# Reschedule of a fused attention + MoE kernel: expert slot turns, input statistics taken ahead, expert weight preparation and logits moved within a step

A Trainium2 kernel in raw Bass, reviewed for correctness before it was run.

## The reference

~~~python
import numpy as np
import jax
import jax.numpy as jnp
def _softmax(x, axis=-1):
    return jax.nn.softmax(x, axis=axis)
def _gelu(x):
    return jax.nn.gelu(x, approximate=True)
def _silu(x):
    return jax.nn.silu(x)
def _sigmoid(x):
    return jax.nn.sigmoid(x)
def _layernorm(x, axis=-1, eps=1e-05):
    m = jnp.mean(x, axis=axis, keepdims=True)
    v = jnp.var(x, axis=axis, keepdims=True)
    return (x - m) / jnp.sqrt(v + eps)
def _scatter_add(tgt, idx, src, axis=0):
    return tgt.at[idx].add(src)
def _segment_sum(src, seg, n):
    return jax.ops.segment_sum(src, seg, n)
kernel_name = 'mk_metaformer_d1_conv_nhwc512_r4_fe1062'
def setup_inputs(seed: int=0):
    np.random.seed(seed)
    _w = jnp.asarray
    def _rec_inputs():
        import jax
        import jax.numpy as jnp
        _gk = jax.random.key(seed)
        x = -0.000125 + 0.9999 * jax.random.normal(jax.random.fold_in(_gk, 1), (16, 16, 16, 128), jnp.float32)
        return x
    x = _rec_inputs()
    def _L0_conv_setup():
        import jax, jax.numpy as jnp
        import numpy as np
        B, H, W, C = (16, 16, 16, 128)
        DIM, VDIM = (64, 64)
        key = jax.random.key(seed)
        ks = jax.random.split(key, 5)
        s = 0.02
        return {'x': jax.random.normal(ks[0], (B, H, W, C), jnp.float32), 'Wq': jax.random.normal(ks[1], (C, DIM), jnp.float32) * s, 'bq': jnp.zeros((DIM,), jnp.float32), 'Wk': jax.random.normal(ks[2], (C, VDIM), jnp.float32) * s, 'bk': jnp.zeros((VDIM,), jnp.float32), 'Wv': jax.random.normal(ks[3], (C, VDIM), jnp.float32) * s, 'bv': jnp.zeros((VDIM,), jnp.float32), 'Wr': jax.random.normal(ks[4], (DIM, C), jnp.float32) * s, 'br': jnp.zeros((C,), jnp.float32)}
    _L0_conv_all = _L0_conv_setup()
    _L0_conv_in = {k: v for k, v in _L0_conv_all.items() if k in ('Wq', 'bq', 'Wk', 'bk', 'Wv', 'bv', 'Wr', 'br')}
    del _L0_conv_all
    def _L0_ffn_setup():
        import jax, jax.numpy as jnp
        import numpy as np
        NUM_EXPERTS = 8
        TOP_K = 2
        key = jax.random.key(seed)
        ks = jax.random.split(key, 6)
        B, S, D, F, E = (2, 512, 128, 384, NUM_EXPERTS)
        scale = 0.02
        return {'x': jax.random.normal(ks[0], (B, S, D), dtype=jnp.float32), 'Wg': jax.random.normal(ks[1], (D, E), dtype=jnp.float32) * scale, 'W1': jax.random.normal(ks[2], (E, D, F), dtype=jnp.float32) * scale, 'W2': jax.random.normal(ks[3], (E, F, D), dtype=jnp.float32) * scale, 'W3': jax.random.normal(ks[4], (E, D, F), dtype=jnp.float32) * scale, 'b3': jax.random.normal(ks[5], (E, F), dtype=jnp.float32) * scale}
    _L0_ffn_all = _L0_ffn_setup()
    _L0_ffn_in = {k: v for k, v in _L0_ffn_all.items() if k in ('Wg', 'W1', 'W2', 'W3', 'b3')}
    del _L0_ffn_all
    return {'x': x, 'L0_conv_Wq': _L0_conv_in['Wq'], 'L0_conv_bq': _L0_conv_in['bq'], 'L0_conv_Wk': _L0_conv_in['Wk'], 'L0_conv_bk': _L0_conv_in['bk'], 'L0_conv_Wv': _L0_conv_in['Wv'], 'L0_conv_bv': _L0_conv_in['bv'], 'L0_conv_Wr': _L0_conv_in['Wr'], 'L0_conv_br': _L0_conv_in['br'], 'L0_ffn_Wg': _L0_ffn_in['Wg'], 'L0_ffn_W1': _L0_ffn_in['W1'], 'L0_ffn_W2': _L0_ffn_in['W2'], 'L0_ffn_W3': _L0_ffn_in['W3'], 'L0_ffn_b3': _L0_ffn_in['b3']}
def reference(x, L0_conv_Wq, L0_conv_bq, L0_conv_Wk, L0_conv_bk, L0_conv_Wv, L0_conv_bv, L0_conv_Wr, L0_conv_br, L0_ffn_Wg, L0_ffn_W1, L0_ffn_W2, L0_ffn_W3, L0_ffn_b3):
    import jax
    import jax.numpy as jnp
    def _L0_conv_ref(x, Wq, bq, Wk, bk, Wv, bv, Wr, br):
        import jax, jax.numpy as jnp
        import numpy as np
        B, H, W, C = (16, 16, 16, 128)
        DIM, VDIM = (64, 64)
        b, h, w, c = x.shape
        n = h * w
        q = (x @ Wq + bq).reshape(b, n, -1)
        k = (x @ Wk + bk).reshape(b, n, -1)
        v = (x @ Wv + bv).reshape(b, n, -1)
        attention_maps = jax.nn.softmax(k, axis=1)
        attention_vectors = jax.nn.softmax(v, axis=1)
        global_descriptors = jnp.einsum('bnd,bnv->bvd', q, attention_maps)
        out = jnp.einsum('bvd,bnv->bnd', global_descriptors, attention_vectors)
        out = out.reshape(b, h, w, -1)
        return out @ Wr + br
    def _L0_ffn_ref(x, Wg, W1, W2, W3, b3):
        import jax, jax.numpy as jnp
        import numpy as np
        NUM_EXPERTS = 8
        TOP_K = 2
        logits = jnp.einsum('bsd,de->bse', x, Wg)
        top_logits, top_idx = jax.lax.top_k(logits, TOP_K)
        top_w = jax.nn.softmax(top_logits, axis=-1)
        onehot = jax.nn.one_hot(top_idx, NUM_EXPERTS, dtype=x.dtype)
        C = jnp.sum(onehot * top_w[..., None], axis=-2)
        h = jnp.einsum('bsd,edf->bsef', x, W1)
        g = jnp.einsum('bsd,edf->bsef', x, W3) + b3
        act = jax.nn.silu(h) * g
        out = jnp.einsum('bse,bsef,efd->bsd', C, act, W2)
        return out
    def _gn(v, G=32, eps=1e-05):
        B_, H_, W_, C_ = v.shape
        g = v.reshape(B_, H_, W_, G, C_ // G)
        m = jnp.mean(g, axis=(1, 2, 4), keepdims=True)
        s = jnp.var(g, axis=(1, 2, 4), keepdims=True)
        return ((g - m) / jnp.sqrt(s + eps)).reshape(v.shape)
    def _ln_c(v, eps=1e-06):
        m = jnp.mean(v, axis=-1, keepdims=True)
        s = jnp.var(v, axis=-1, keepdims=True)
        return (v - m) / jnp.sqrt(s + eps)
    def _ln_t(v, eps=1e-05):
        m = jnp.mean(v, axis=-1, keepdims=True)
        s = jnp.var(v, axis=-1, keepdims=True)
        return (v - m) / jnp.sqrt(s + eps)
    def _to_tokens(v):
        B_, H_, W_, C_ = v.shape
        return v.reshape(B_, H_ * W_, C_)
    def _from_tokens(t, like):
        return t.reshape(like.shape)
    x = x + _L0_conv_ref(_ln_c(x), L0_conv_Wq, L0_conv_bq, L0_conv_Wk, L0_conv_bk, L0_conv_Wv, L0_conv_bv, L0_conv_Wr, L0_conv_br)
    t = _to_tokens(x)
    t = t + _L0_ffn_ref(_ln_t(t), L0_ffn_Wg, L0_ffn_W1, L0_ffn_W2, L0_ffn_W3, L0_ffn_b3)
    x = _from_tokens(t, x)
    return x
_drawn_inputs = setup_inputs
def setup_inputs(seed=0):
    import zlib
    import numpy as np
    out = dict(_drawn_inputs(seed))
    spreads = {'L0_conv_bq': (0.0, 0.8),
     'L0_conv_bk': (0.0, 0.8),
     'L0_conv_bv': (0.0, 0.8),
     'L0_conv_br': (0.0, 0.1)}
    factors = {'L0_conv_Wq': 8.0,
     'L0_conv_Wk': 8.0,
     'L0_conv_Wv': 8.0,
     'L0_conv_Wr': 8.0,
     'L0_ffn_Wg': 8.0,
     'L0_ffn_W1': 7.884,
     'L0_ffn_W2': 7.832,
     'L0_ffn_W3': 7.863,
     'L0_ffn_b3': 8.0}
    for name, (base, spread) in spreads.items():
        noise = np.random.default_rng([zlib.crc32(name.encode()), seed]).standard_normal(out[name].shape)
        drawn = base * np.exp(spread * noise) if base else spread * noise
        out[name] = jnp.asarray(drawn.astype(out[name].dtype))
    for name, factor in factors.items():
        out[name] = (out[name] * factor).astype(out[name].dtype)
    return out
~~~

## The kernel before

This version passed the check below.

Parts that the change does not touch are left out, as marked.

~~~python
from contextlib import ExitStack
import concourse.bass as bass
from concourse import mybir
F32 = mybir.dt.float32
F32R = mybir.dt.float32r
BF16 = mybir.dt.bfloat16
I32 = mybir.dt.int32
U32 = mybir.dt.uint32
ALU = mybir.AluOpType
ACT = mybir.ActivationFunctionType
AX = mybir.AxisListType
P = 128
LN_C_EPS = 1e-6
LN_T_EPS = 1e-5
def ds(start, size):
    return slice(start, start + size) if isinstance(start, int) else bass.ds(start, size)
class Step:
    def __init__(self, pair, offset):
        self.pair, self.offset = pair, offset
        self.par = offset % 2
        self.half = pair + offset // 2
        self.n = pair * 2 + offset
    def shift(self, k):
        return Step(self.pair, self.offset + k)
class Slot:
    def __init__(self, n, ring, tiles):
# ... lines 27 to 29 left out
        self.round = n // ring
    def shift(self, k):
        return Slot(self.n + k, self.size, self.tiles)
    def has(self, k):
        return 0 <= self.n + k < self.tiles
def build(nc, x, Wq, bq, Wk, bk, Wv, bv, Wr, br, Wg, W1, W2, W3, b3, out):
    B, H, W, C = x.shape
    TOK = B * H * W
    NT = TOK // P
    DIM = Wq.shape[1]
    VDIM = Wk.shape[1]
    E, _, F = W1.shape
    TPU = 4
    NU = NT // TPU
    IMG = H * W
    K = 2
    KF = F // P
    CE = C + E
    REGION = TOK + P
    NS = (K * TOK + E * (P - 1)) // P
    SPARE = NS - K * TOK // P
    LOADED_FIRST = 3
    TURNS = {4: {k: k - 2 for k in range(1, 8)},
             5: {k: 6 + k for k in range(8)},
             6: {k: 14 + k for k in range(8)},
             7: {k: 22 + k for k in range(8)},
             8: {k: 30 + k for k in range(8)}}
    FIRST_STEP = 4
    FINAL = 38
    PHASES = ((2, 0, 16), (4, 16, 32), (6, 32, 48), (7, 48, NS))
    PADS_BEHIND = 47
    EARLY_PHASE = 1
    EARLY_UNITS = PHASES[EARLY_PHASE][0] + 1
    MOST = max(end - first for _, first, end in PHASES)
    ROW = P + 2
    RING = 16
    RESULTS = 8
    LAST_RING = 4
    DEST, WEIGHT = P, P + 1
    assert IMG == 2 * P and C == P and 2 * DIM == P and 2 * VDIM == P and NU % 2 == 0
    for unit, _, end in PHASES[:-1]:
        assert (unit + 1) * TPU * K * P - E * (P - 1) > (end - 1) * P
    x_tok = x.rearrange("b h w c -> (b h w) c").rearrange("(b p s) c -> p b (s c)", p=P, s=2)
    out_tok = out.rearrange("b h w c -> (b h w) c").rearrange("(b p s) c -> p b (s c)", p=P, s=2)
    sorted_rows = nc.dram_tensor("sorted_rows", [E * REGION + SPARE * P, ROW], F32)
    result_rows = nc.dram_tensor("result_rows", [K * TOK + (E + SPARE) * P, P], F32)
    with ExitStack() as ctx:
        def sb(name, shape, dt=F32):
            return ctx.enter_context(nc.sbuf_tensor(name, shape, dt))
        def sem(name):
            return ctx.enter_context(nc.semaphore(name))
        bank = [ctx.enter_context(nc.psum_tensor(f"bank{i}", [P, 512], F32)) for i in range(8)]
# ... lines 82 to 109 left out
        ones_row = sb("ones_row", [P, P], F32R)
        wq_t = sb("wq_t", [DIM, C])
        wqr = sb("wqr", [P, CE])
        bq_wide = sb("bq_wide", [DIM, P])
        bqr = sb("bqr", [P, CE])
        wg = sb("wg", [P, E])
        wg_mid = sb("wg_mid", [P, E])
        w_down = sb("w_down", [P, E, F])
        w_up = sb("w_up", [P, E, 2, 2, F], F32R)
        x_all = sb("x_all", [P, NT, C])
        x1_all = x_all
        stats = sb("stats", [P, 2, TPU, 6])
        mean_var = sb("mean_var", [P, 2, TPU, 2])
        var_eps = sb("var_eps", [P, 2, TPU])
        log_var = sb("log_var", [P, 2, TPU])
        rough = sb("rough", [P, 2, TPU])
        newton = [sb(f"newton{i}", [P, 2, TPU]) for i in range(2)]
        rstd = sb("rstd", [P, 2, TPU])
        shift = sb("shift", [P, 2, TPU])
        xn = [sb(f"xn{i}", [P, TPU, C]) for i in range(2)]
        xn_t = sb("xn_t", [P, TPU * P])
        neg_max = sb("neg_max", [P, 2])
        exp_bias = sb("exp_bias", [P, 2])
        exps = sb("exps", [P, 2, IMG])
        exp_sum = sb("exp_sum", [P, 2])
# ... lines 135 to 198 left out
        UC = TPU * C
# ... lines 200 to 274 left out
        pool_steps = sem("pool_steps")
        waited_dve = sem("waited_dve")
        waited_pool = sem("waited_pool")
        waited_pe = sem("waited_pe")
# ... lines 279 to 296 left out
        y_sb = sem("y_sb")
        y_out = [sem(f"y_out{i}") for i in range(RING)]
        y_in = [[sem(f"y_in{i}_{k}") for k in range(K)] for i in range(LAST_RING)]
        half_ready = sem("half_ready")
        res_ready = sem("res_ready")
        out_done = sem("out_done")
        POOL_CONSTS = 8
        RANK = 2 * CE
        COUNTS = 2 * CE
        EXPERT_LOADS = 16 * 2
        SCATTERS = K * TPU
        block = ctx.enter_context(nc.Block())
        def at_least(eng, semaphore, value):
            if not (isinstance(value, int) and value <= 0):
                eng.wait_ge(semaphore, value)
        def wait_in_front(eng, own, *waits):
            for semaphore, value in waits:
                eng.wait_ge(semaphore, value)
            eng.sem_inc(own, 1)
        def exists(u):
            return 0 <= u.n < NU
        def has_norms(m):
            return 0 <= m.n < NU + 3
        def mean_var_read(n):
            return [] if isinstance(n, int) and n <= 0 else [(shift_ready, n)]
        def wait_norms(eng, m):
            if exists(m.shift(-1)):
                eng.wait_ge(xn_ready, m.n)
            else:
                at_least(eng, tn_ready, m.n - 3)
        def run_units(iteration):
            for i in range(-3, NU + 1):
                iteration(Step(0, i))
        def slot_of_turn(i, k):
            n = TURNS.get(i.n, {}).get(k)
            return None if n is None else Slot(n, RING, NS)
        def late(s):
            return s.n >= FINAL
        def spare(s):
            return late(s) and (s.n - FINAL) % 2 == 1
        def h_of(s):
            return bank[0 if spare(s) else 5][:, 0:F]
        def g_of(s):
            return bank[1 if spare(s) else 6][:, 0:F]
        def act_t_of(s):
            return bank[2 if spare(s) else 7][:, 0:F]
        def rows_t_of(s):
            return bank[3][:, 0:P] if s.n > FINAL else bank[5][:, F:F + P]
        def experts_of_step(i):
            return {-1: (None, 0), 0: (1, 2), 1: (3, 4), 2: (5, 6), 3: (7, None)}.get(i.n, (None, None))
# ... lines 347 to 357 left out
        def _(sp):
# ... lines 359 to 363 left out
            for dst, src in ((wkv[:, 0:VDIM], Wk), (wkv[:, VDIM:P], Wv),
                             (bkv[0:VDIM, :], bk.unsqueeze(1)), (bkv[VDIM:P, :], bv.unsqueeze(1))):
                sp.dma_start(dst, src).then_inc(kv_in, 16)
            for u in range(1, 4):
                load_x(Step(0, u))
            def load_experts_of(first, last, done):
                sp.dma_start(w_raw[:, first:last, 0, :], W1[first:last].rearrange("e c f -> c e f")).then_inc(done, 16)
                sp.dma_start(w_raw[:, first:last, 1, :], W3[first:last].rearrange("e c f -> c e f")).then_inc(done, 16)
            sp.dma_start(b3_in8[:], b3).then_inc(b3_in, 16)
            load_experts_of(0, LOADED_FIRST, early_in)
            for u in range(4, NU):
                load_x(Step(0, u))
            load_experts_of(LOADED_FIRST, E, late_in)
            for k in range(KF):
                sp.dma_start(w_down[:, :, k * C:(k + 1) * C],
                             W2[:, k * P:(k + 1) * P, :].rearrange("e p d -> p e d")).then_inc(down_in, 16)
            sp.wait_ge(pool_consts, POOL_CONSTS)
            for i in range(SPARE):
                first = E * REGION + i * P
                sp.dma_start(sorted_rows[first:first + P, :], pad_rows[:, E + i, :]).then_inc(pads_in, 16)
            sp.wait_ge(b3_hi_ready, 1)
            sp.wait_ge(b3_lo_ready, 1)
            for e in range(E):
                sp.wait_ge(up_lo_ready, e + 1)
                for half, part in enumerate((b3_hi, b3_lo)):
                    sp.dma_start(w_up[:].bitcast(F32)[P - 1:P, e, 1, half, :],
                                 part[:].bitcast(F32)[e:e + 1, :]).then_inc(b3_rows_in, 16)
            def load_rows(s):
                for p, (unit, first, _) in enumerate(PHASES):
                    if s.n == first:
                        if p == len(PHASES) - 1:
                            sp.wait_ge(pads_in, 16 * (E + SPARE))
                        sp.wait_ge(table_ready, p + 1)
                        wait_scattered(sp, Step(0, unit - 1))
                        wait_scattered(sp, Step(0, unit))
                at_least(sp, y_out[s.ring], s.round * 16)
                row = sp.value_load(slot_row[0:1, s.n:s.n + 1], min_val=0, max_val=E * REGION + (SPARE - 1) * P)
                sp.dma_start(xs[s.ring][:], sorted_rows[ds(row, P), :]).then_inc(xs_in[s.ring], 16)
            for n in range(NS):
                load_rows(Slot(n, RING, NS))
                if n == PADS_BEHIND:
                    sp.wait_ge(count_ready, 1)
                    for e in range(E):
                        pad_region(sp, e)
            def load_results(u, k):
                at_least(sp, y_in[u.ring][k], u.round * 16)
                src = result_rows[ds(u.n * TPU * P + k * TOK, TPU * P), :]
                sp.dma_start(both[:, ds((u.n * K + k) * UC, UC)].rearrange("p (b m) -> p b m", b=2),
                             src.rearrange("(b p s) c -> p b (s c)", p=P, s=2)).then_inc(y_in[u.ring][k], 16)
            def wait_tiles(table):
                for b in range(RING):
                    count = sp.value_load(table[0:1, b:b + 1], min_val=16, max_val=16 * ((NS + RING - 1) // RING))
                    wait_in_front(sp, waited_sp, (y_out[b], count))
            sp.wait_ge(half_table, 1)
            wait_tiles(early_half)
            for u in range(EARLY_UNITS):
                for k in range(K):
                    load_results(Slot(u, LAST_RING, NU), k)
            wait_tiles(first_half)
            for u in range(EARLY_UNITS, NU):
                load_results(Slot(u, LAST_RING, NU), 1)
            for n in range(NS - RING, NS):
                sp.wait_ge(y_out[n % RING], 16 * (n // RING + 1))
            for u in range(EARLY_UNITS, NU):
                load_results(Slot(u, LAST_RING, NU), 0)
        @block.tensor
        def _(pe):
            def transpose_wq():
                pe.wait_ge(proj_in, 16 * 3)
                nc.tensor.transpose(bank[7][0:DIM, 0:P], wq[:], ident[:]).then_inc(wq_t_ps, 1)
            def weights_product():
# ... lines 435 to 494 left out
            def attend(u):
# ... lines 496 to 501 left out
                last.then_inc(attn_ps, 1)
            def logits_of_x(u):
                at_least(pe, x1_ready, u.n - 1)
                at_least(pe, x_logits_sb, u.n)
# ... lines 506 to 509 left out
            def count_rows(p):
                pe.wait_ge(rows_ready, PHASES[p][0] + 1)
                pe.wait_ge(mix_sb, min(PHASES[p][0] + 2, NU))
                nc.tensor.matmul(bank[1][:, COUNTS:COUNTS + E], all_ones[:], seen[:],
                                 start=True, stop=True).then_inc(counts_ps, 1)
            def rank(u):
# ... lines 516 to 527 left out
                last.then_inc(rank_ps, 1)
            def remake_up(e, j):
                if j == 0:
                    pe.wait_ge(early_in if e < LOADED_FIRST else late_in, EXPERT_LOADS)
                    pe.wait_ge(elim_ready, 1)
                    at_least(pe, up_lo_ready, e - 1)
                last = nc.tensor.matmul(up_banks(e)[j][:, 0:F], elim[:], w_raw[:, e, j, :], start=True, stop=True)
                if j == 1:
                    last.then_inc(up_ps, 1)
            def keep_busy(n, o=bank[7]):
                for _ in range(n):
                    nc.tensor.matmul(o[:].rearrange("p (a b) -> p a b", a=4), all_ones[:],
                                     all_ones[:].unsqueeze(1).broadcast_to([P, 4, P]), start=True, stop=True)
            def transpose_rows(s):
                if s.n == FINAL + 1:
                    pe.wait_ge(place_steps, 3 * NU)
                pe.wait_ge(xs_in[s.ring], 16 * s.round + 16)
                nc.tensor.transpose(rows_t_of(s), xs[s.ring][:, 0:P], ident[:]).then_inc(xst_ps, 1)
# ... lines 546 to 551 left out
            def transpose_act(s):
                if s.n == FINAL + 1:
                    pe.wait_ge(x1_ready, NU)
                if s.n > FINAL:
                    pe.wait_ge(act_ready, s.n + 1)
                elif s.n == 0:
                    pe.wait_ge(act_ready, 1)
                else:
                    pe.wait_ge(act_ready, s.n + 1)
                    pe.wait_ge(act_t_ready, s.n)
# ... lines 562 to 565 left out
            def down(s, e):
                if s.n >= FINAL - 1:
                    pe.wait_ge(act_t_ready, s.n + 1)
                at_least(pe, y_sb, s.n)
                for k in range(KF):
                    last = nc.tensor.matmul(bank[4][:, 0:C], act_t[s.par][:, k * P:(k + 1) * P],
                                            w_down[:, ds(e, 1), k * C:(k + 1) * C].rearrange("p a c -> p (a c)"),
                                            start=(k == 0), stop=(k == KF - 1))
                last.then_inc(y_ps, 1)
            experts = {}
            def load_experts(p):
                _, first, end = PHASES[p]
                pe.wait_ge(table_ready, p + 1)
                _, values = nc.values_load_multi_w_load_instructions(
                    slot_expert[0:1, first:end], engines=(mybir.EngineType.PE,), min_val=0, max_val=E - 1,
                    skip_runtime_bounds_check_because="VectorE clamps slot_expert to 0 .. E-1 when it writes it")
                for i in list(experts):
                    if i < first - 6:
                        del experts[i]
                for i, value in enumerate(values):
                    experts[first + i] = value
            def turn(s):
                if s is None:
                    return
                if s.n == -1:
                    pe.wait_ge(up_lo_ready, E)
                    pe.wait_ge(b3_rows_in, 16 * 2 * E)
                    pe.wait_ge(down_in, 16 * KF)
                if s.has(-2):
                    transpose_act(s.shift(-2))
                if s.has(-3):
                    down(s.shift(-3), experts[s.n - 3])
                if s.has(0):
                    pe.wait_ge(xs_lo_ready, s.n + 1)
                if s.has(1):
                    transpose_rows(s.shift(1))
                if s.has(0):
                    if s.n == FINAL + 1:
                        pe.wait_ge(exp_done, NU)
                        pe.wait_ge(count_read, len(PHASES))
                    up(s, 0, experts[s.n])
                    if 0 < s.n <= FINAL:
                        pe.wait_ge(act_ready, s.n)
                    up(s, 1, experts[s.n])
            def iteration(i):
                later, new, old = i.shift(2), i.shift(1), i.shift(-1)
                middle, end = experts_of_step(i)
                _, before = experts_of_step(old)
                turn(slot_of_turn(i, 0))
                if exists(i) and i.n >= FIRST_STEP:
                    transpose_probs(i)
                if exists(old):
                    rank(old)
                for p, (unit, _, _) in enumerate(PHASES[:-1]):
                    if i.n - 2 == unit:
                        load_experts(p)
                turn(slot_of_turn(i, 1))
                if exists(i):
                    weigh_tokens(i)
                if exists(new):
                    logits_of_x(new)
                if i.n == -2:
                    transpose_wq()
                    transpose_wr()
                    mean_of_wg()
                    keep_busy(5, bank[4])
                if middle is not None:
                    at_least(pe, up_lo_ready, middle - 1)
                    keep_busy(4)
                    remake_up(middle, 0)
                turn(slot_of_turn(i, 2))
                if exists(i):
                    mix_channels(i)
                if middle is not None:
                    keep_busy(3)
                    remake_up(middle, 1)
                turn(slot_of_turn(i, 3))
                turn(slot_of_turn(i, 4))
                if exists(i):
                    spread_br(i)
                    attend(i)
                for p, (unit, _, _) in enumerate(PHASES):
                    if old.n == unit:
                        count_rows(p)
                turn(slot_of_turn(i, 5))
                if exists(later):
                    transpose_xn(later)
                if exists(new) and new.n < FIRST_STEP:
                    transpose_probs(new)
                if i.n == -2:
                    keep_busy(3, bank[4])
                if end is not None and i.n >= 0:
                    remake_up(end, 0)
                turn(slot_of_turn(i, 6))
                turn(slot_of_turn(i, 7))
                if exists(later):
                    project_kv(later)
                if i.n == -2:
                    logits_of_weights()
                if i.n == -1:
                    weights_product()
                    remake_up(end, 0)
                if end is not None:
                    remake_up(end, 1)
            pe.wait_ge(dve_consts, 1)
            keep_busy(14)
            pe.wait_ge(pool_consts, POOL_CONSTS)
            pe.wait_ge(kv_in, 16 * 4)
            run_units(iteration)
            for n in range(FINAL, NS + 3):
                if n == PHASES[-1][1]:
                    load_experts(len(PHASES) - 1)
                turn(Slot(n, RING, NS))
        @block.scalar
        def _(act):
# ... lines 681 to 706 left out
            def normalise_x(u):
                act.wait_ge(shift_ready, u.n + 1)
                at_least(act, xk_ps, u.n - 1)
                for t in range(TPU):
# ... lines 711 to 741 left out
            def normalise_t(u):
                act.wait_ge(shift_ready, u.n + 4)
                wait_scattered(act, u.shift(-2))
                for t in range(TPU):
                    last = nc.scalar.activation(
# ... lines 747 to 749 left out
                last.then_inc(tn_ready, 1)
            def round_weights(e):
                act.wait_ge(up_ps, e + 1)
                for j in range(2):
# ... lines 754 to 758 left out
            def rough_rstd(m):
                act.wait_ge(var_ready, m.n + 1)
                at_least(act, shift_ready, m.n)
                nc.scalar.activation(log_var[:], var_eps[:], ACT.Ln).then_inc(log_steps, 1)
                act.wait_ge(log_steps, m.n + 1)
                nc.scalar.activation(rough[:], log_var[:], ACT.Exp, scale=-0.5).then_inc(rough_ready, 1)
# ... lines 765 to 799 left out
            def iteration(i):
# ... lines 801 to 826 left out
                if exists(old):
                    exp_gap(old)
                if i.n >= FIRST_STEP:
                    nc.scalar.preload_act_table_set("silu_and_others")
                turn(slot_of_turn(i, 1))
                if exists(i):
                    copy_xk(i)
                if before is not None:
                    round_weights(before)
                turn(slot_of_turn(i, 2))
                if exists(old):
                    normalise_t(old)
                turn(slot_of_turn(i, 3))
                if i.n >= 0 and exists(later):
                    normalise_x(later)
                turn(slot_of_turn(i, 4))
                if i.n >= 0 and exists(new):
                    normalise_probs(new)
                if middle is not None:
                    round_weights(middle)
                turn(slot_of_turn(i, 5))
                turn(slot_of_turn(i, 6))
                if i.n != -1 and exists(later):
                    copy_xnt(later)
                turn(slot_of_turn(i, 7))
            run_units(iteration)
            for n in range(FINAL, NS + 3):
                turn(Slot(n, RING, NS))
            def store(u, k):
                act.wait_ge(res_ready, u + 1)
                act.dma_start(out_tok[:, u * 2:u * 2 + 2, :],
                              both[:, (u * K + k) * UC:(u * K + k + 1) * UC].rearrange("p (b m) -> p b m", b=2)
                              ).then_inc(out_done, 16)
            for u in range(NU):
                store(u, last_half(u))
            act.wait_ge(out_done, 16 * NU)
        @block.vector
        def _(dve):
            nc.vector.memset(all_ones[:], 1.0).then_inc(dve_consts, 1)
            nc.vector.memset(eps[:, 0], LN_C_EPS)
            nc.vector.memset(eps[:, 1], LN_T_EPS)
            nc.vector.memset(mean_var[:], 0.0)
            nc.vector.memset(seen[:], 0.0)
            nc.vector.memset(two_ones[:], 0.0)
# ... lines 871 to 877 left out
            def convert_consts():
# ... lines 879 to 884 left out
                nc.vector.memset(row_buf[1][:, :, :, C - 1], 1.0)
                nc.vector.tensor_scalar(elim[:], ident[:], ident[:, P - 1:P], None, ALU.subtract).then_inc(elim_ready, 1)
                dve.wait_ge(elim_ready, 1)
                nc.vector.tensor_tensor(up_to[:], iota_e[0:1, :].unsqueeze(1).broadcast_to([1, E, E]),
                                        iota_e[0:1, :].unsqueeze(2).broadcast_to([1, E, E]), ALU.is_le)
                nc.vector.tensor_tensor(from_e[:], iota_e[0:1, :].unsqueeze(1).broadcast_to([1, E, E]),
                                        iota_e[0:1, :].unsqueeze(2).broadcast_to([1, E, E]), ALU.is_ge)
                nc.vector.tensor_scalar(back_ids[:], slot_ids[:], float((E - 1) * REGION), None, ALU.add)
            def after(ins, semaphore, value):
                ins.then_inc(semaphore, 1)
                dve.wait_ge(semaphore, value)
            def stats_of_x(u):
                wait_in_front(dve, waited_dve, (x_in[u.par], u.half * 16 + 16))
                for t in range(TPU):
                    last = nc.vector.bn_stats(stats[:, 0, t, :],
                                              x_all[:, ds(u.n * TPU + t, 1), :].rearrange("p a c -> p (a c)"))
                last.then_inc(bn_c_steps, 1)
                wait_in_front(dve, waited_dve, (bn_c_steps, u.n * 2 + 1), *mean_var_read(u.n))
                for t in range(TPU):
                    last = nc.vector.bn_aggr(mean_var[:, 0, t, :], stats[:, 0, t, :])
                last.then_inc(bn_c_steps, 1)
            def stats_of_x1(u):
                wait_in_front(dve, waited_dve, (x1_ready, u.n + 1))
                for t in range(TPU):
                    last = nc.vector.bn_stats(stats[:, 1, t, :],
                                              x1_all[:, ds(u.n * TPU + t, 1), :].rearrange("p a c -> p (a c)"))
                last.then_inc(bn_t_steps, 1)
                wait_in_front(dve, waited_dve, (bn_t_steps, u.n * 2 + 1), *mean_var_read(u.n + 3))
                for t in range(TPU):
                    last = nc.vector.bn_aggr(mean_var[:, 1, t, :], stats[:, 1, t, :])
                last.then_inc(bn_t_steps, 1)
            def add_eps(m):
                at_least(dve, rough_ready, m.n)
                if exists(m):
                    dve.wait_ge(bn_c_steps, m.n * 2 + 2)
                at_least(dve, bn_t_steps, (m.n - 2) * 2)
                nc.vector.tensor_tensor(var_eps[:], mean_var[:, :, :, 1], eps[:], ALU.add).then_inc(var_ready, 1)
            def find_shift(m):
                dve.wait_ge(rough_ready, m.n + 1)
                after(nc.vector.scalar_tensor_tensor(out=newton[0][:], in0=var_eps[:], scalar=-0.5, in1=rough[:],
                                                     op0=ALU.mult, op1=ALU.mult), newton_steps, m.n * 3 + 1)
                after(nc.vector.tensor_tensor(newton[1][:], newton[0][:], rough[:], ALU.mult),
                      newton_steps, m.n * 3 + 2)
                wait_norms(dve, m)
                after(nc.vector.scalar_tensor_tensor(out=rstd[:], in0=newton[1][:], scalar=1.5, in1=rough[:],
                                                     op0=ALU.add, op1=ALU.mult), newton_steps, m.n * 3 + 3)
                nc.vector.tensor_tensor(std_x[m.par][:], var_eps[:, 0], rstd[:, 0], ALU.mult)
                nc.vector.scalar_tensor_tensor(out=shift[:], in0=mean_var[:, :, :, 0], scalar=-1.0, in1=rstd[:],
                                               op0=ALU.mult, op1=ALU.mult).then_inc(shift_ready, 1)
            def split_br():
                dve.wait_ge(br_hi_ready, 1)
                nc.vector.tensor_tensor(br_lo[:], br_row[:], br_hi[:].bitcast(F32), ALU.subtract)
                after(nc.vector.tensor_scalar(br_first[:], br_hi[:].bitcast(F32), ident[0:2, 0:1], None, ALU.mult),
                      br_steps, 1)
                nc.vector.scalar_tensor_tensor(out=br_parts[0:2, :], in0=br_lo[:].bitcast(F32), scalar=ident[0:2, 1:2],
                                               in1=br_first[:], op0=ALU.mult, op1=ALU.add).then_inc(br_ready, 1)
            def add_mix_bias(u):
                dve.wait_ge(mix_ps, u.n + 1)
                at_least(dve, attn_ps, u.n)
                nc.vector.tensor_tensor(mix[VDIM:P, :].rearrange("p (m c) -> p m c", m=2),
# ... lines 945 to 957 left out
            def add_x(u):
# ... lines 959 to 963 left out
                last.then_inc(x1_ready, 1)
            def scale_x_logits(u):
                dve.wait_ge(x_logits_ps, u.n + 1)
                nc.vector.tensor_tensor(x_logits[u.par][:],
# ... lines 968 to 984 left out
            def scale_gap(u):
                dve.wait_ge(shift_ready, u.n + 4)
                nc.vector.tensor_tensor(gap_scaled[:], gap[:], rstd[:, 1], ALU.mult).then_inc(gap_ready, 1)
            def centre_wg():
                dve.wait_ge(small_in, 16 * 3)
# ... lines 990 to 1002 left out
            def split_up(e):
                dve.wait_ge(up_hi_ready, e + 1)
                for j in range(2):
                    last = nc.vector.tensor_tensor(w_up[:, e, j, 1, :], up_banks(e)[j][:, 0:F],
                                                   w_up[:].bitcast(F32)[:, e, j, 0, :], ALU.subtract)
                last.then_inc(up_lo_ready, 1)
            def split_b3():
                dve.wait_ge(b3_hi_ready, 1)
                nc.vector.tensor_tensor(b3_lo[:], b3_in8[:], b3_hi[:].bitcast(F32),
                                        ALU.subtract).then_inc(b3_lo_ready, 1)
            def weigh_and_place(u):
                rows_i = row_buf[u.par][:].bitcast(I32)
                wait_scattered(dve, u.shift(-2))
                dve.wait_ge(gap_exp_ready, u.n + 1)
                after(nc.vector.tensor_scalar(gap_den[:], gap_exp[:], 1.0, None, ALU.add), weight_steps, u.n * 2 + 1)
# ... lines 1018 to 1042 left out
            def share_rows(p):
# ... lines 1044 to 1046 left out
                if last:
                    nc.vector.tensor_copy(count_i[:], counts).then_inc(count_ready, 1)
                link(nc.vector.tensor_scalar(count_up[:], counts, float(P - 1 if last else 0), None, ALU.add))
                linked()
# ... lines 1051 to 1138 left out
            def turn(s):
                if s is None:
                    return
                if s.has(1):
                    split_rows(s.shift(1))
                if s.has(0):
                    gated(s)
            def iteration(i):
                later, new, old = i.shift(2), i.shift(1), i.shift(-1)
                middle, _ = experts_of_step(i)
                _, before = experts_of_step(old)
                phase = [p for p, (unit, _, _) in enumerate(PHASES) if old.n == unit]
                turn(slot_of_turn(i, 0))
                if i.n < 0 and has_norms(later):
                    find_shift(later)
                if exists(new):
                    max_kv(new)
                if i.n >= 0 and has_norms(later):
                    find_shift(later)
                if exists(old):
                    scale_gap(old)
                turn(slot_of_turn(i, 1))
                if exists(new):
                    invert_sums(new)
                turn(slot_of_turn(i, 2))
                if exists(old):
                    weigh_and_place(old)
                if exists(new):
                    scale_x_logits(new)
                if i.n == -1:
                    convert_consts()
                    stats_of_x(i.shift(3))
                    add_eps(i.shift(3))
                    split_br()
                    split_b3()
                turn(slot_of_turn(i, 3))
                if exists(i):
                    add_mix_bias(i)
                turn(slot_of_turn(i, 4))
                if i.n != -1 and exists(i.shift(3)):
                    stats_of_x(i.shift(3))
                if before is not None:
                    split_up(before)
                turn(slot_of_turn(i, 5))
                if exists(i):
                    add_logits(i)
                    choose_pair(i)
                    add_x(i)
                for p in phase:
                    share_rows(p)
                turn(slot_of_turn(i, 6))
                if exists(i):
                    stats_of_x1(i)
                if i.n != -1 and has_norms(i.shift(3)):
                    add_eps(i.shift(3))
                if i.n == -2:
                    dve.wait_ge(proj_in, 16 * 3)
# ... lines 1196 to 1225 left out
        def _(pool):
# ... lines 1227 to 1236 left out
            nc.gpsimd.iota(dest_ids[:].rearrange("p (b s) k -> p b s k", s=2), [[2 * P, NT // 2], [1, 2], [TOK, K]],
                           base=0, channel_multiplier=2).then_inc(pool_consts, 1)
            nc.gpsimd.iota(slot_ids_i[:], [[P, NS]], base=0, channel_multiplier=0).then_inc(pool_consts, 1)
            nc.gpsimd.iota(ring_upi[:], [[-P, RING]], base=(PHASES[-1][1] + RING - 1) * P,
                           channel_multiplier=0).then_inc(pool_consts, 1)
            nc.gpsimd.iota(pad_rows[:].bitcast(I32)[:, :, DEST], [[P, E + SPARE]], base=K * TOK,
                           channel_multiplier=1).then_inc(pool_consts, 1)
            def scatter_rows(u, first, end):
                if first == 0:
                    wait_in_front(pool, waited_pool, (tn_ready, u.n + 1), (rows_ready, u.n + 1))
                for c in range(first, end):
                    k, t = c // TPU, c % TPU
                    nc.gpsimd.indirect_dma_start(
                        out=sorted_rows.ap(),
                        out_offset=bass.IndirectOffsetOnAxis(ap=position[u.par][:, c:c + 1], axis=0),
                        in_=row_buf[u.par][:, t, k, :], in_offset=None).then_inc(scattered[u.par], 16)
            def scatter_result(s):
                wait_in_front(pool, waited_pool, (y_sb, s.n + 1))
                nc.gpsimd.indirect_dma_start(
                    out=result_rows.ap(),
                    out_offset=bass.IndirectOffsetOnAxis(ap=xs[s.ring][:].bitcast(I32)[:, DEST:DEST + 1], axis=0),
                    in_=ys[s.n % RESULTS][:], in_offset=None).then_inc(y_out[s.ring], 16)
            def turn(s):
                if s is None:
# ... lines 1261 to 1272 left out
INPUTS = ("x", "L0_conv_Wq", "L0_conv_bq", "L0_conv_Wk", "L0_conv_bk", "L0_conv_Wv", "L0_conv_bv", "L0_conv_Wr",
          "L0_conv_br", "L0_ffn_Wg", "L0_ffn_W1", "L0_ffn_W2", "L0_ffn_W3", "L0_ffn_b3")
def kernel(**inputs):
# ... lines 1276 to 1280 left out
    for name in INPUTS:
        a = np.ascontiguousarray(inputs[name])
        arrays[f"{name}_dram"] = a
        args.append(nc.dram_tensor(f"{name}_dram", a.shape, mybir.dt.from_np(a.dtype), kind="ExternalInput").ap())
    out = nc.dram_tensor("out_dram", inputs["x"].shape, F32, kind="ExternalOutput").ap()
# ... lines 1286 to 1289 left out
~~~

## The change

The change smooths the load of the unit pipeline. Expert slot turns start two places later (`FINAL` 38 to 36), and statistics of later x units are taken in the early, idle VectorE steps, with `mean_var` widened to one block per step. The x logits move behind the channel mix on both TensorE and VectorE. Expert 1's weight preparation moves to the end of step 0, filler matmuls are dropped, and the sync engine reads the second wait table before it issues the early result loads.

~~~diff
--- before.py
+++ after.py
@@ -48,15 +48,12 @@
     REGION = TOK + P
     NS = (K * TOK + E * (P - 1)) // P
     SPARE = NS - K * TOK // P
     LOADED_FIRST = 3
-    TURNS = {4: {k: k - 2 for k in range(1, 8)},
-             5: {k: 6 + k for k in range(8)},
-             6: {k: 14 + k for k in range(8)},
-             7: {k: 22 + k for k in range(8)},
-             8: {k: 30 + k for k in range(8)}}
     FIRST_STEP = 4
-    FINAL = 38
+    TURNS = {FIRST_STEP: {k: k - 4 for k in range(3, 8)}}
+    TURNS.update({step: {k: (step - FIRST_STEP) * 8 - 4 + k for k in range(8)} for step in range(FIRST_STEP + 1, NU + 1)})
+    FINAL = 36
     PHASES = ((2, 0, 16), (4, 16, 32), (6, 32, 48), (7, 48, NS))
     PADS_BEHIND = 47
     EARLY_PHASE = 1
     EARLY_UNITS = PHASES[EARLY_PHASE][0] + 1
@@ -118,9 +115,9 @@
         w_up = sb("w_up", [P, E, 2, 2, F], F32R)
         x_all = sb("x_all", [P, NT, C])
         x1_all = x_all
         stats = sb("stats", [P, 2, TPU, 6])
-        mean_var = sb("mean_var", [P, 2, TPU, 2])
+        mean_var = sb("mean_var", [P, NU + 3, 2, TPU, 2])
         var_eps = sb("var_eps", [P, 2, TPU])
         log_var = sb("log_var", [P, 2, TPU])
         rough = sb("rough", [P, 2, TPU])
         newton = [sb(f"newton{i}", [P, 2, TPU]) for i in range(2)]
@@ -316,10 +313,8 @@
         def exists(u):
             return 0 <= u.n < NU
         def has_norms(m):
             return 0 <= m.n < NU + 3
-        def mean_var_read(n):
-            return [] if isinstance(n, int) and n <= 0 else [(shift_ready, n)]
         def wait_norms(eng, m):
             if exists(m.shift(-1)):
                 eng.wait_ge(xn_ready, m.n)
             else:
@@ -409,18 +404,21 @@
                 at_least(sp, y_in[u.ring][k], u.round * 16)
                 src = result_rows[ds(u.n * TPU * P + k * TOK, TPU * P), :]
                 sp.dma_start(both[:, ds((u.n * K + k) * UC, UC)].rearrange("p (b m) -> p b m", b=2),
                              src.rearrange("(b p s) c -> p b (s c)", p=P, s=2)).then_inc(y_in[u.ring][k], 16)
-            def wait_tiles(table):
-                for b in range(RING):
-                    count = sp.value_load(table[0:1, b:b + 1], min_val=16, max_val=16 * ((NS + RING - 1) // RING))
+            def counts_of(table):
+                return [sp.value_load(table[0:1, b:b + 1], min_val=16, max_val=16 * ((NS + RING - 1) // RING))
+                        for b in range(RING)]
+            def wait_tiles(counts):
+                for b, count in enumerate(counts):
                     wait_in_front(sp, waited_sp, (y_out[b], count))
             sp.wait_ge(half_table, 1)
-            wait_tiles(early_half)
+            wait_tiles(counts_of(early_half))
+            first_counts = counts_of(first_half)
             for u in range(EARLY_UNITS):
                 for k in range(K):
                     load_results(Slot(u, LAST_RING, NU), k)
-            wait_tiles(first_half)
+            wait_tiles(first_counts)
             for u in range(EARLY_UNITS, NU):
                 load_results(Slot(u, LAST_RING, NU), 1)
             for n in range(NS - RING, NS):
                 sp.wait_ge(y_out[n % RING], 16 * (n // RING + 1))
@@ -579,9 +577,9 @@
                 _, values = nc.values_load_multi_w_load_instructions(
                     slot_expert[0:1, first:end], engines=(mybir.EngineType.PE,), min_val=0, max_val=E - 1,
                     skip_runtime_bounds_check_because="VectorE clamps slot_expert to 0 .. E-1 when it writes it")
                 for i in list(experts):
-                    if i < first - 6:
+                    if i < first - 8:
                         del experts[i]
                 for i, value in enumerate(values):
                     experts[first + i] = value
             def turn(s):
@@ -621,24 +619,21 @@
                         load_experts(p)
                 turn(slot_of_turn(i, 1))
                 if exists(i):
                     weigh_tokens(i)
-                if exists(new):
-                    logits_of_x(new)
                 if i.n == -2:
                     transpose_wq()
                     transpose_wr()
                     mean_of_wg()
                     keep_busy(5, bank[4])
-                if middle is not None:
-                    at_least(pe, up_lo_ready, middle - 1)
-                    keep_busy(4)
+                if middle is not None and i.n > 0:
                     remake_up(middle, 0)
                 turn(slot_of_turn(i, 2))
                 if exists(i):
                     mix_channels(i)
-                if middle is not None:
-                    keep_busy(3)
+                if exists(new):
+                    logits_of_x(new)
+                if middle is not None and i.n > 0:
                     remake_up(middle, 1)
                 turn(slot_of_turn(i, 3))
                 turn(slot_of_turn(i, 4))
                 if exists(i):
@@ -653,9 +648,12 @@
                 if exists(new) and new.n < FIRST_STEP:
                     transpose_probs(new)
                 if i.n == -2:
                     keep_busy(3, bank[4])
-                if end is not None and i.n >= 0:
+                if i.n == 0:
+                    for j in range(2):
+                        remake_up(middle, j)
+                elif end is not None and i.n > 0:
                     remake_up(end, 0)
                 turn(slot_of_turn(i, 6))
                 turn(slot_of_turn(i, 7))
                 if exists(later):
@@ -663,8 +661,9 @@
                 if i.n == -2:
                     logits_of_weights()
                 if i.n == -1:
                     weights_product()
+                if end is not None and i.n <= 0:
                     remake_up(end, 0)
                 if end is not None:
                     remake_up(end, 1)
             pe.wait_ge(dve_consts, 1)
@@ -841,14 +840,16 @@
                     normalise_x(later)
                 turn(slot_of_turn(i, 4))
                 if i.n >= 0 and exists(new):
                     normalise_probs(new)
-                if middle is not None:
+                if middle is not None and i.n > 0:
                     round_weights(middle)
                 turn(slot_of_turn(i, 5))
                 turn(slot_of_turn(i, 6))
                 if i.n != -1 and exists(later):
                     copy_xnt(later)
+                if i.n == 0:
+                    round_weights(middle)
                 turn(slot_of_turn(i, 7))
             run_units(iteration)
             for n in range(FINAL, NS + 3):
                 turn(Slot(n, RING, NS))
@@ -898,28 +899,28 @@
                 for t in range(TPU):
                     last = nc.vector.bn_stats(stats[:, 0, t, :],
                                               x_all[:, ds(u.n * TPU + t, 1), :].rearrange("p a c -> p (a c)"))
                 last.then_inc(bn_c_steps, 1)
-                wait_in_front(dve, waited_dve, (bn_c_steps, u.n * 2 + 1), *mean_var_read(u.n))
+                wait_in_front(dve, waited_dve, (bn_c_steps, u.n * 2 + 1))
                 for t in range(TPU):
-                    last = nc.vector.bn_aggr(mean_var[:, 0, t, :], stats[:, 0, t, :])
+                    last = nc.vector.bn_aggr(mean_var[:, u.n, 0, t, :], stats[:, 0, t, :])
                 last.then_inc(bn_c_steps, 1)
             def stats_of_x1(u):
                 wait_in_front(dve, waited_dve, (x1_ready, u.n + 1))
                 for t in range(TPU):
                     last = nc.vector.bn_stats(stats[:, 1, t, :],
                                               x1_all[:, ds(u.n * TPU + t, 1), :].rearrange("p a c -> p (a c)"))
                 last.then_inc(bn_t_steps, 1)
-                wait_in_front(dve, waited_dve, (bn_t_steps, u.n * 2 + 1), *mean_var_read(u.n + 3))
+                wait_in_front(dve, waited_dve, (bn_t_steps, u.n * 2 + 1))
                 for t in range(TPU):
-                    last = nc.vector.bn_aggr(mean_var[:, 1, t, :], stats[:, 1, t, :])
+                    last = nc.vector.bn_aggr(mean_var[:, u.n + 3, 1, t, :], stats[:, 1, t, :])
                 last.then_inc(bn_t_steps, 1)
             def add_eps(m):
                 at_least(dve, rough_ready, m.n)
                 if exists(m):
                     dve.wait_ge(bn_c_steps, m.n * 2 + 2)
                 at_least(dve, bn_t_steps, (m.n - 2) * 2)
-                nc.vector.tensor_tensor(var_eps[:], mean_var[:, :, :, 1], eps[:], ALU.add).then_inc(var_ready, 1)
+                nc.vector.tensor_tensor(var_eps[:], mean_var[:, m.n, :, :, 1], eps[:], ALU.add).then_inc(var_ready, 1)
             def find_shift(m):
                 dve.wait_ge(rough_ready, m.n + 1)
                 after(nc.vector.scalar_tensor_tensor(out=newton[0][:], in0=var_eps[:], scalar=-0.5, in1=rough[:],
                                                      op0=ALU.mult, op1=ALU.mult), newton_steps, m.n * 3 + 1)
@@ -928,9 +929,9 @@
                 wait_norms(dve, m)
                 after(nc.vector.scalar_tensor_tensor(out=rstd[:], in0=newton[1][:], scalar=1.5, in1=rough[:],
                                                      op0=ALU.add, op1=ALU.mult), newton_steps, m.n * 3 + 3)
                 nc.vector.tensor_tensor(std_x[m.par][:], var_eps[:, 0], rstd[:, 0], ALU.mult)
-                nc.vector.scalar_tensor_tensor(out=shift[:], in0=mean_var[:, :, :, 0], scalar=-1.0, in1=rstd[:],
+                nc.vector.scalar_tensor_tensor(out=shift[:], in0=mean_var[:, m.n, :, :, 0], scalar=-1.0, in1=rstd[:],
                                                op0=ALU.mult, op1=ALU.mult).then_inc(shift_ready, 1)
             def split_br():
                 dve.wait_ge(br_hi_ready, 1)
                 nc.vector.tensor_tensor(br_lo[:], br_row[:], br_hi[:].bitcast(F32), ALU.subtract)
@@ -1157,26 +1158,34 @@
                     find_shift(later)
                 if exists(old):
                     scale_gap(old)
                 turn(slot_of_turn(i, 1))
+                if i.n == 0:
+                    stats_of_x(Step(0, 4))
                 if exists(new):
                     invert_sums(new)
                 turn(slot_of_turn(i, 2))
                 if exists(old):
                     weigh_and_place(old)
-                if exists(new):
+                if i.n == 0:
+                    stats_of_x(Step(0, 5))
+                    stats_of_x(Step(0, 6))
+                if i.n == -1:
                     scale_x_logits(new)
                 if i.n == -1:
                     convert_consts()
                     stats_of_x(i.shift(3))
                     add_eps(i.shift(3))
                     split_br()
                     split_b3()
+                    stats_of_x(Step(0, 3))
                 turn(slot_of_turn(i, 3))
                 if exists(i):
                     add_mix_bias(i)
+                if i.n != -1 and exists(new):
+                    scale_x_logits(new)
                 turn(slot_of_turn(i, 4))
-                if i.n != -1 and exists(i.shift(3)):
+                if i.n < -1 or i.n == 4:
                     stats_of_x(i.shift(3))
                 if before is not None:
                     split_up(before)
                 turn(slot_of_turn(i, 5))
~~~

## The check

The check is the build for the chip, then a run in the instruction-level simulator with its race detector on. The run must end, and the outputs must be finite and agree with the reference within bounds. The ways it can end:

A. it passes
B. a data race: two accesses to the same memory (SBUF, PSUM or DRAM) that nothing orders, a PSUM bank conflict among them
C. a semaphore race: a wait that different increments can meet, or an increment or clear that is not ordered with a wait and can change what the wait sees
D. deadlock or hang: instructions wait on each other for ever, whether the build finds the cycle, the simulator stops, or the run times out
E. NaN or inf turns up in an output or on the way
F. wrong values: finite, but they differ from the reference by more than the check allows
G. a read of memory that was never written or still holds another tile's data, or an access out of bounds
H. the build refuses the kernel: no space, an operand or instruction that the hardware rules do not allow, or a check of the builder such as low-precision accumulation
I. the chip stops the program with an error

## The review, before the run

The sizes are NU = 8, NS = 71, TPU = 4 and K = 2.

**Single `stats` buffer (least trusted).** Previously `add_eps` waited on `bn_c_steps` between any two `stats_of_x` calls. Now step 0 runs `stats_of_x(Step(0, 5))` and `stats_of_x(Step(0, 6))` back to back.
- The four `bn_aggr` of unit 5 read `stats[:, 0, t, :]` and raise `bn_c_steps` to 12.
- Unit 6 then waits only for `x_in[0] >= 64` before its `bn_stats` overwrites the same bytes. Units 4 and 5 are separated only by `invert_sums`.
- This is write-after-read on one in-order engine. The write follows the read in program order, and the hazard the Trainium skill's VectorE page measures is read-after-write.
- The read-after-write here is still covered by the `(bn_c_steps, u.n * 2 + 1)` wait. A detector that wants a semaphore for same-engine write-after-read would object here.

**`mean_var`.** x writes block u, x1 writes block u+3, and `add_eps(m)` and `find_shift(m)` read block m.
- `has_norms` limits m to 0..10, and the shape has NU + 3 = 11 blocks.
- The x1 halves of blocks 0..2 and the x halves of 8..10 keep the memset zeros. Their variance becomes eps, so Ln and the Newton step stay finite.
- No block is reused, so dropping `mean_var_read` is sound. The buffer grows by 640 B per partition.

**Statistics counts.** Units run as 0 (step -3), 1 (-2), 2 and 3 (-1), 4, 5 and 6 (0), 7 (step 4). Each runs once and in order, so `bn_c_steps` values hold. `add_eps(3)` needs 8, which is reached in step -1. The SP queues the x loads before its waits on later results, so the earlier VectorE waits close no cycle.

**x logits.** TensorE now runs `mix_channels(i)` then `logits_of_x(i+1)`. VectorE runs `add_mix_bias(i)` then `scale_x_logits(i+1)`, so the two orders match.
- Step -1 has its own `scale_x_logits` call, giving eight in all.
- `logits_of_x` needs `x1_ready >= i` and `x_logits_sb >= i+1`, both from the previous step.
- Second doubt: `mix_sb` no longer implies that the x-logits PSUM has been read. If `spread_br` or `attend` write that bank and relied on `mix_sb` alone, this is a bank conflict. Their bodies are not shown. `spread_br` runs before `attend`, so it probably has its own wait.

**Expert weights.** Order is 0 (step -1), 1 then 2 (step 0), 3 then 4, 5 then 6, 7; each gets j=0 then j=1 once.
- `remake_up` keeps `at_least(pe, up_lo_ready, e - 1)`, so removing the filler's copy of that wait is harmless.
- `round_weights(1)` follows `copy_xnt(2)` on ScalarE. TensorE's `remake_up(1)` comes before `project_kv(2)` and needs nothing later. No cycle appears.

**Turns.** Step 4 takes slots -1..3, then 4..11, 12..19, 20..27 and 28..35, and the tail loop starts at 36. This is contiguous.
- Phase 1 experts load in step 6 after turn 12, and slot 16 is computed at k=4. Phase 2 loads in step 8 after turn 28, and slot 32 follows at k=4.
- The oldest experts still needed are 10, 26 and 45. Deletion stops below 8, 24 and 40.
- The expert values that the trace holds on TensorE peak at 47, against 45 before.
- `FINAL` stays even and the tail loop still begins at it, so the bank 0..3 hand-over waits keep their meaning.

**Result tables.** `first_half` is now read before the early result loads. Both tables already had only `half_table >= 1` as an explicit guard. Sixteen counts stay live on the SP. This is safe if that increment follows both tables; the writer is not shown.

**Numerics.** Real data take the same arithmetic; only unused lanes change.

The `stats` overwrite is ordered by VectorE's in-order reads, and no visible deadlock or count error remains.

Chances: A 50%, B 34%, C 2%, D 4%, E 1%, F 2%, G 2%, H 4%, I 1%.
Forecast: A.

## The result

The version failed with a data race.

~~~text
RaceCondition: Single-core race (core 0)
WRITE(stats) without proper synchronization with prior op READ(stats) which is DVE instruction #90, but this WRITE is only synchronized with DVE instructions through #89.
Prior Instruction I-7965 : DVE BNStatsAggregate out=[dt.float32@mean_var_set+64:[[176, 128], [1, 2]]] in=[dt.float32@stats_set:[[48, 128], [1, 6]]] 
Current Instruction I-7974 : DVE BNStats out=[dt.float32@stats_set:[[48, 128], [1, 6]]] in=[dt.float32@x_all_set+2560:[[4096, 128], [1, 128]]] 
~~~

## The repair

A later version passed the same check. Against the failing version:

~~~diff
--- before.py
+++ after.py
@@ -109,19 +109,19 @@
         wqr = sb("wqr", [P, CE])
         bq_wide = sb("bq_wide", [DIM, P])
         bqr = sb("bqr", [P, CE])
         wg = sb("wg", [P, E])
         wg_mid = sb("wg_mid", [P, E])
         w_down = sb("w_down", [P, E, F])
         w_up = sb("w_up", [P, E, 2, 2, F], F32R)
         x_all = sb("x_all", [P, NT, C])
         x1_all = x_all
-        stats = sb("stats", [P, 2, TPU, 6])
+        stats = sb("stats", [P, NU + 1, TPU, 6])
         mean_var = sb("mean_var", [P, NU + 3, 2, TPU, 2])
         var_eps = sb("var_eps", [P, 2, TPU])
         log_var = sb("log_var", [P, 2, TPU])
         rough = sb("rough", [P, 2, TPU])
         newton = [sb(f"newton{i}", [P, 2, TPU]) for i in range(2)]
         rstd = sb("rstd", [P, 2, TPU])
         shift = sb("shift", [P, 2, TPU])
         xn = [sb(f"xn{i}", [P, TPU, C]) for i in range(2)]
         xn_t = sb("xn_t", [P, TPU * P])
@@ -891,34 +891,34 @@
                 nc.vector.tensor_tensor(from_e[:], iota_e[0:1, :].unsqueeze(1).broadcast_to([1, E, E]),
                                         iota_e[0:1, :].unsqueeze(2).broadcast_to([1, E, E]), ALU.is_ge)
                 nc.vector.tensor_scalar(back_ids[:], slot_ids[:], float((E - 1) * REGION), None, ALU.add)
             def after(ins, semaphore, value):
                 ins.then_inc(semaphore, 1)
                 dve.wait_ge(semaphore, value)
             def stats_of_x(u):
                 wait_in_front(dve, waited_dve, (x_in[u.par], u.half * 16 + 16))
                 for t in range(TPU):
-                    last = nc.vector.bn_stats(stats[:, 0, t, :],
+                    last = nc.vector.bn_stats(stats[:, u.n, t, :],
                                               x_all[:, ds(u.n * TPU + t, 1), :].rearrange("p a c -> p (a c)"))
                 last.then_inc(bn_c_steps, 1)
                 wait_in_front(dve, waited_dve, (bn_c_steps, u.n * 2 + 1))
                 for t in range(TPU):
-                    last = nc.vector.bn_aggr(mean_var[:, u.n, 0, t, :], stats[:, 0, t, :])
+                    last = nc.vector.bn_aggr(mean_var[:, u.n, 0, t, :], stats[:, u.n, t, :])
                 last.then_inc(bn_c_steps, 1)
             def stats_of_x1(u):
                 wait_in_front(dve, waited_dve, (x1_ready, u.n + 1))
                 for t in range(TPU):
-                    last = nc.vector.bn_stats(stats[:, 1, t, :],
+                    last = nc.vector.bn_stats(stats[:, NU, t, :],
                                               x1_all[:, ds(u.n * TPU + t, 1), :].rearrange("p a c -> p (a c)"))
                 last.then_inc(bn_t_steps, 1)
                 wait_in_front(dve, waited_dve, (bn_t_steps, u.n * 2 + 1))
                 for t in range(TPU):
-                    last = nc.vector.bn_aggr(mean_var[:, u.n + 3, 1, t, :], stats[:, 1, t, :])
+                    last = nc.vector.bn_aggr(mean_var[:, u.n + 3, 1, t, :], stats[:, NU, t, :])
                 last.then_inc(bn_t_steps, 1)
             def add_eps(m):
                 at_least(dve, rough_ready, m.n)
                 if exists(m):
                     dve.wait_ge(bn_c_steps, m.n * 2 + 2)
                 at_least(dve, bn_t_steps, (m.n - 2) * 2)
                 nc.vector.tensor_tensor(var_eps[:], mean_var[:, m.n, :, :, 1], eps[:], ALU.add).then_inc(var_ready, 1)
             def find_shift(m):
                 dve.wait_ge(rough_ready, m.n + 1)
~~~

## Which parts matter

Each of these was run through the same check:

- only the part of the repair at lines 900 to 900 (from `last = nc.vector.bn_stats(stats[:, 0, t, :],`) of the failing version: was refused by the build ("IndexError: index 2 for dimension 1 is out of range [0, 2) for [128, 2, 4, 6]. Note bass does not support negative indexing. /   line 1215, in _: run_units(iteration) /   line 324, in run_units: iteration(Step(0, i))")
- only the part of the repair at lines 905 to 905 (from `last = nc.vector.bn_aggr(mean_var[:, u.n, 0, t, :], stats[:, 0, t, :])`) of the failing version: was refused by the build ("IndexError: index 2 for dimension 1 is out of range [0, 2) for [128, 2, 4, 6]. Note bass does not support negative indexing. /   line 1215, in _: run_units(iteration) /   line 324, in run_units: iteration(Step(0, i))")
- only the part of the repair at lines 910 to 910 (from `last = nc.vector.bn_stats(stats[:, 1, t, :],`) of the failing version: was refused by the build ("IndexError: index 8 for dimension 1 is out of range [0, 2) for [128, 2, 4, 6]. Note bass does not support negative indexing. /   line 1215, in _: run_units(iteration) /   line 324, in run_units: iteration(Step(0, i))")
- only the part of the repair at lines 915 to 915 (from `last = nc.vector.bn_aggr(mean_var[:, u.n + 3, 1, t, :], stats[:, 1, t,`) of the failing version: was refused by the build ("IndexError: index 8 for dimension 1 is out of range [0, 2) for [128, 2, 4, 6]. Note bass does not support negative indexing. /   line 1215, in _: run_units(iteration) /   line 324, in run_units: iteration(Step(0, i))")
- the repair without its part at lines 118 to 118 (from `stats = sb("stats", [P, 2, TPU, 6])`) of the failing version: was refused by the build ("IndexError: index 2 for dimension 1 is out of range [0, 2) for [128, 2, 4, 6]. Note bass does not support negative indexing. /   line 1215, in _: run_units(iteration) /   line 324, in run_units: iteration(Step(0, i))")
- the repair without its part at lines 900 to 900 (from `last = nc.vector.bn_stats(stats[:, 0, t, :],`) of the failing version: read memory that it had not written, or went out of bounds ("RuntimeError: Attempt to read data for sbuf tensor stats (id: 44) accessed memory that's uninitialized")

## Why

**The fault.** All x units share one row of `stats`: `nc.vector.bn_stats(stats[:, 0, t, :],` writes it and `nc.vector.bn_aggr(mean_var[:, u.n, 0, t, :], stats[:, 0, t, :])` reads it. The wait inside `stats_of_x`, `(bn_c_steps, u.n * 2 + 1)`, orders the four `bn_aggr` behind their own `bn_stats`. Nothing in the function makes the next unit's `bn_stats` wait for the previous unit's `bn_aggr`.

Before the change that order came from outside. Each `stats_of_x` was followed in its step by `add_eps`, which waits `dve.wait_ge(bn_c_steps, m.n * 2 + 2)`, the count that the last `bn_aggr` raises.

The change calls `stats_of_x(Step(0, 4))`, then units 5 and 6, all in step 0, with no `add_eps` between them.

**The message, counted out.**
- A block of `mean_var` is 2 × 4 × 2 = 16 elements, so `mean_var_set+64` is block 4. The prior instruction is unit 4's `bn_aggr` with t = 0.
- `x_all_set+2560` is 20 × 128, so tile 20, which is unit 5 with t = 0.
- Offsets are therefore elements. Read as bytes, the second instruction would be unit 1 with t = 1, which does not write `stats` at offset 0.
- Unit 4's inner wait is `bn_c_steps >= 9`, raised by its last `bn_stats`. That fits "only synchronized with DVE instructions through #89", with #90 the first `bn_aggr` behind it.

At i = 0 the slot turns are empty and `weigh_and_place(old)` is skipped. Only `invert_sums` runs between units 4 and 5, and the message shows that whatever it waits on does not reach #90.

**Other neighbours.**
- Units 2 and 3 have `add_eps(i.shift(3))` between them, waiting for `bn_c_steps >= 6`.
- Units 3 and 4 have `find_shift` between them, whose `after(...)` waits on later VectorE instructions.
- Units 5 and 6 have nothing between them. By the same reading that pair is unordered too, but the run stopped at the first pair.

**The repair.** `stats` becomes `[P, NU + 1, TPU, 6]`, and the writer and reader in `stats_of_x` both use row `u.n`. Each x row is then written once and never reused, so the hazard is gone, not merely hidden.

The row count and the two x indices belong together:
- Without line 118 the build reports "index 2 for dimension 1 is out of range".
- Lines 900 or 905 alone are refused in the same way.
- Without line 900 the reader takes rows that nobody wrote, and the run ends on uninitialised memory in `stats`.

Lines 910 and 915 move the x1 statistics to row `NU`. Alone, each is refused with index 8. They keep x1 out of row 1, which is now unit 1's. No run shows whether the repair could do without them. They do not touch the reported pair.

**Not the cause.** Removing `mean_var_read` did not open this race. That wait stood behind the four `bn_stats`, so it never ordered their write, and `mean_var` has its own blocks now. Nothing in the message points at the moved turns, logits, expert preparation or result tables, and the repaired version passes with all of them as the change left them.

A smaller repair may be `at_least(dve, bn_c_steps, u.n * 2)` at the head of `stats_of_x`, not run. The increments it waits for come earlier on the same engine, so it closes no cycle.

## On a chip

Harm on a chip looks unlikely but is not settled: each overwritten slot is read by a `bn_aggr` at least four VectorE instructions earlier in program order. The Trainium skill's VectorE page describes a drain after each operation, though it says that an operation that is not held starts earlier, and its measured stale reads between two operations are all read-after-write; nothing shown measures this write-after-read case.

## The review in hindsight

The review found the buffer, the two missing waits and even the reported pair ("Units 4 and 5 are separated only by `invert_sums`"). It also said that a detector wanting a semaphore here would object, gave B 34%, and still chose A.

The step that went wrong is the closing line: "The `stats` overwrite is ordered by VectorE's in-order reads". It took program order on one engine as enough for a race detector. It drew that from the skill's hazard being read-after-write, which is a statement about the chip and not about the check.

The code held evidence against that. The deleted `mean_var_read` was a same-engine write-after-read guard: VectorE waited for `shift_ready`, raised by VectorE's own `find_shift` after reading `mean_var`, before `bn_aggr` wrote it again. The change gave `mean_var` a block per step when it dropped that guard, and left `stats` with a single x row. A version that passed and guarded one such buffer explicitly suggested that the other needed the same.

The remaining clearances, such as the `mean_var` blocks and the `bn_c_steps` counts, are not contradicted by the runs.

## What to carry to other kernels

When a helper with a private scratch buffer is called more often or earlier, look for the wait that used to sit between two calls, since it may belong to another function such as `add_eps` here. Under this race detector, a VectorE rewrite of a buffer that VectorE read earlier needs a semaphore wait covering that read or an explicit drain between them, or a separate row for each call. When rows are added, change the shape, the writer and the reader together: the partial repairs run here ended in an index error or an uninitialised read.
